# Attention pass: preparing the segment-start rows of the next chunk ahead of time, across the scalar and tensor queues

A Trainium2 kernel in raw Bass, reviewed for correctness before it was run.

## The reference

~~~python
import numpy as np
import jax
import jax.numpy as jnp
def _softmax(x, axis=-1):
    return jax.nn.softmax(x, axis=axis)
def _gelu(x):
    return jax.nn.gelu(x, approximate=True)
def _silu(x):
    return jax.nn.silu(x)
def _sigmoid(x):
    return jax.nn.sigmoid(x)
def _layernorm(x, axis=-1, eps=1e-05):
    m = jnp.mean(x, axis=axis, keepdims=True)
    v = jnp.var(x, axis=axis, keepdims=True)
    return (x - m) / jnp.sqrt(v + eps)
def _scatter_add(tgt, idx, src, axis=0):
    return tgt.at[idx].add(src)
def _segment_sum(src, seg, n):
    return jax.ops.segment_sum(src, seg, n)
kernel_name = 'mk_gnn_ffn_d1_gnn_r32_b0f516'
def setup_inputs(seed: int=0):
    np.random.seed(seed)
    _w = jnp.asarray
    def _rec_inputs():
        import jax
        import jax.numpy as jnp
        _gk = jax.random.key(seed)
        x = -8.776e-05 + 1 * jax.random.normal(jax.random.fold_in(_gk, 1), (3125, 256), jnp.float32)
        _s = jax.random.randint(jax.random.fold_in(_gk, 2), (25000,), 0, 3125, jnp.int32)
        _d = jax.random.randint(jax.random.fold_in(_gk, 3), (25000,), 0, 3125, jnp.int32)
        _loop = jnp.arange(3125, dtype=jnp.int32)
        src = jnp.concatenate([_s, _d, _loop])
        dst = jnp.concatenate([_d, _s, _loop])
        _o = jnp.argsort(dst, stable=True)
        src = src[_o]
        dst = dst[_o]
        return (x, src, dst)
    x, src, dst = _rec_inputs()
    def _L0_gnn_setup():
        import jax, jax.numpy as jnp
        import numpy as np
        N = 625
        E = 10000
        HID = 256
        H = 4
        D = HID // H
        FF = 4 * HID
        def _layernorm(x, g, b, eps=1e-05):
            mu = jnp.mean(x, axis=-1, keepdims=True)
            var = jnp.var(x, axis=-1, keepdims=True)
            return (x - mu) * jax.lax.rsqrt(var + eps) * g + b
        def _transformer_conv(x, edge_index, Wq, bq, Wk, bk, Wv, bv, Wskip, bskip):
            src, dst = (edge_index[0], edge_index[1])
            n = x.shape[0]
            q = (x @ Wq + bq).reshape(n, H, D)
            k = (x @ Wk + bk).reshape(n, H, D)
            v = (x @ Wv + bv).reshape(n, H, D)
            qi = q[dst]
            kj = k[src]
            vj = v[src]
            alpha = jnp.sum(qi * kj, axis=-1) / jnp.sqrt(jnp.float32(D))
            m = jax.ops.segment_max(alpha, dst, num_segments=n)
            ex = jnp.exp(alpha - m[dst])
            denom = jax.ops.segment_sum(ex, dst, num_segments=n)
            a = ex / (denom[dst] + 1e-16)
            out = jax.ops.segment_sum(a[..., None] * vj, dst, num_segments=n)
            out = out.reshape(n, H * D)
            return out + x @ Wskip + bskip
        key = jax.random.key(seed)
        ks = jax.random.split(key, 20)
        w = lambda i, sh: jax.random.normal(ks[i], sh, dtype=jnp.float32) * 0.02
        return {'x': jax.random.normal(ks[0], (N, HID), dtype=jnp.float32), 'edge_index': jax.random.randint(ks[1], (2, E), 0, N, dtype=jnp.int64), 'Wq': w(2, (HID, HID)), 'bq': jnp.zeros((HID,), jnp.float32), 'Wk': w(3, (HID, HID)), 'bk': jnp.zeros((HID,), jnp.float32), 'Wv': w(4, (HID, HID)), 'bv': jnp.zeros((HID,), jnp.float32), 'Wskip': w(5, (HID, HID)), 'bskip': jnp.zeros((HID,), jnp.float32), 'ln1_g': jnp.ones((HID,), jnp.float32), 'ln1_b': jnp.zeros((HID,), jnp.float32), 'W1': w(6, (HID, FF)), 'b1': jnp.zeros((FF,), jnp.float32), 'W2': w(7, (FF, HID)), 'b2': jnp.zeros((HID,), jnp.float32), 'ln2_g': jnp.ones((HID,), jnp.float32), 'ln2_b': jnp.zeros((HID,), jnp.float32)}
    _L0_gnn_all = _L0_gnn_setup()
    _L0_gnn_in = {k: v for k, v in _L0_gnn_all.items() if k in ('Wq', 'bq', 'Wk', 'bk', 'Wv', 'bv', 'Wskip', 'bskip', 'ln1_g', 'ln1_b', 'W1', 'b1', 'W2', 'b2', 'ln2_g', 'ln2_b')}
    del _L0_gnn_all
    def _L0_ffn_setup():
        import jax, jax.numpy as jnp
        import numpy as np
        BN_EPS = 0.001
        def _bn(h, g, b, m, v):
            return g * (h - m) * jax.lax.rsqrt(v + BN_EPS) + b
        key = jax.random.key(seed)
        ks = jax.random.split(key, 8)
        B, F, Df = (256, 64, 256)
        E, H, D = (8, 256, 256)
        s1 = 1.0 / np.sqrt(Df)
        s2 = 1.0 / np.sqrt(H)
        return {'x': jax.random.normal(ks[0], (B, F, Df), jnp.float32), 'Wr': jax.random.normal(ks[1], (Df, E), jnp.float32) * s1, 'br': jnp.zeros((E,), jnp.float32), 'W1': jax.random.normal(ks[2], (E, Df, H), jnp.float32) * s1, 'b1': jnp.zeros((E, H), jnp.float32), 'g1': jnp.ones((E, H), jnp.float32), 'be1': jnp.zeros((E, H), jnp.float32), 'm1': jnp.zeros((E, H), jnp.float32), 'v1': jnp.ones((E, H), jnp.float32), 'W2': jax.random.normal(ks[3], (E, H, H), jnp.float32) * s2, 'b2': jnp.zeros((E, H), jnp.float32), 'g2': jnp.ones((E, H), jnp.float32), 'be2': jnp.zeros((E, H), jnp.float32), 'm2': jnp.zeros((E, H), jnp.float32), 'v2': jnp.ones((E, H), jnp.float32), 'Wo': jax.random.normal(ks[4], (E, H, D), jnp.float32) * s2, 'bo': jnp.zeros((E, D), jnp.float32)}
    _L0_ffn_all = _L0_ffn_setup()
    _L0_ffn_in = {k: v for k, v in _L0_ffn_all.items() if k in ('Wr', 'br', 'W1', 'b1', 'g1', 'be1', 'm1', 'v1', 'W2', 'b2', 'g2', 'be2', 'm2', 'v2', 'Wo', 'bo')}
    del _L0_ffn_all
    return {'x': x, 'src': src, 'dst': dst, 'L0_gnn_Wq': _L0_gnn_in['Wq'], 'L0_gnn_bq': _L0_gnn_in['bq'], 'L0_gnn_Wk': _L0_gnn_in['Wk'], 'L0_gnn_bk': _L0_gnn_in['bk'], 'L0_gnn_Wv': _L0_gnn_in['Wv'], 'L0_gnn_bv': _L0_gnn_in['bv'], 'L0_gnn_Wskip': _L0_gnn_in['Wskip'], 'L0_gnn_bskip': _L0_gnn_in['bskip'], 'L0_gnn_ln1_g': _L0_gnn_in['ln1_g'], 'L0_gnn_ln1_b': _L0_gnn_in['ln1_b'], 'L0_gnn_W1': _L0_gnn_in['W1'], 'L0_gnn_b1': _L0_gnn_in['b1'], 'L0_gnn_W2': _L0_gnn_in['W2'], 'L0_gnn_b2': _L0_gnn_in['b2'], 'L0_gnn_ln2_g': _L0_gnn_in['ln2_g'], 'L0_gnn_ln2_b': _L0_gnn_in['ln2_b'], 'L0_ffn_Wr': _L0_ffn_in['Wr'], 'L0_ffn_br': _L0_ffn_in['br'], 'L0_ffn_W1': _L0_ffn_in['W1'], 'L0_ffn_b1': _L0_ffn_in['b1'], 'L0_ffn_g1': _L0_ffn_in['g1'], 'L0_ffn_be1': _L0_ffn_in['be1'], 'L0_ffn_m1': _L0_ffn_in['m1'], 'L0_ffn_v1': _L0_ffn_in['v1'], 'L0_ffn_W2': _L0_ffn_in['W2'], 'L0_ffn_b2': _L0_ffn_in['b2'], 'L0_ffn_g2': _L0_ffn_in['g2'], 'L0_ffn_be2': _L0_ffn_in['be2'], 'L0_ffn_m2': _L0_ffn_in['m2'], 'L0_ffn_v2': _L0_ffn_in['v2'], 'L0_ffn_Wo': _L0_ffn_in['Wo'], 'L0_ffn_bo': _L0_ffn_in['bo']}
def reference(x, src, dst, L0_gnn_Wq, L0_gnn_bq, L0_gnn_Wk, L0_gnn_bk, L0_gnn_Wv, L0_gnn_bv, L0_gnn_Wskip, L0_gnn_bskip, L0_gnn_ln1_g, L0_gnn_ln1_b, L0_gnn_W1, L0_gnn_b1, L0_gnn_W2, L0_gnn_b2, L0_gnn_ln2_g, L0_gnn_ln2_b, L0_ffn_Wr, L0_ffn_br, L0_ffn_W1, L0_ffn_b1, L0_ffn_g1, L0_ffn_be1, L0_ffn_m1, L0_ffn_v1, L0_ffn_W2, L0_ffn_b2, L0_ffn_g2, L0_ffn_be2, L0_ffn_m2, L0_ffn_v2, L0_ffn_Wo, L0_ffn_bo):
    import jax
    import jax.numpy as jnp
    def _L0_gnn_ref(x, edge_index, Wq, bq, Wk, bk, Wv, bv, Wskip, bskip, ln1_g, ln1_b, W1, b1, W2, b2, ln2_g, ln2_b):
        import jax, jax.numpy as jnp
        import numpy as np
        N = 625
        E = 10000
        HID = 256
        H = 4
        D = HID // H
        FF = 4 * HID
        def _layernorm(x, g, b, eps=1e-05):
            mu = jnp.mean(x, axis=-1, keepdims=True)
            var = jnp.var(x, axis=-1, keepdims=True)
            return (x - mu) * jax.lax.rsqrt(var + eps) * g + b
        def _transformer_conv(x, edge_index, Wq, bq, Wk, bk, Wv, bv, Wskip, bskip):
            src, dst = (edge_index[0], edge_index[1])
            n = x.shape[0]
            q = (x @ Wq + bq).reshape(n, H, D)
            k = (x @ Wk + bk).reshape(n, H, D)
            v = (x @ Wv + bv).reshape(n, H, D)
            qi = q[dst]
            kj = k[src]
            vj = v[src]
            alpha = jnp.sum(qi * kj, axis=-1) / jnp.sqrt(jnp.float32(D))
            m = jax.ops.segment_max(alpha, dst, num_segments=n)
            ex = jnp.exp(alpha - m[dst])
            denom = jax.ops.segment_sum(ex, dst, num_segments=n)
            a = ex / (denom[dst] + 1e-16)
            out = jax.ops.segment_sum(a[..., None] * vj, dst, num_segments=n)
            out = out.reshape(n, H * D)
            return out + x @ Wskip + bskip
        x_new = _transformer_conv(x, edge_index, Wq, bq, Wk, bk, Wv, bv, Wskip, bskip)
        h = _layernorm(x + x_new, ln1_g, ln1_b)
        ffn = jax.nn.gelu(h @ W1 + b1, approximate=False) @ W2 + b2
        return _layernorm(h + ffn, ln2_g, ln2_b)
    def _L0_ffn_ref(x, Wr, br, W1, b1, g1, be1, m1, v1, W2, b2, g2, be2, m2, v2, Wo, bo):
        import jax, jax.numpy as jnp
        import numpy as np
        BN_EPS = 0.001
        def _bn(h, g, b, m, v):
            return g * (h - m) * jax.lax.rsqrt(v + BN_EPS) + b
        feat = jnp.mean(x, axis=0)
        w = jax.nn.softmax(feat @ Wr + br, axis=-1)
        h = jnp.einsum('bfd,edh->bfeh', x, W1) + b1
        h = jax.nn.relu(_bn(h, g1, be1, m1, v1))
        h = jnp.einsum('bfeh,ehk->bfek', h, W2) + b2
        h = jax.nn.relu(_bn(h, g2, be2, m2, v2))
        y = jnp.einsum('bfeh,ehd->bfed', h, Wo) + bo
        return jnp.einsum('bfed,fe->bfd', y, w)
    edge_index = jnp.stack([src, dst])
    x = x + _L0_gnn_ref(_layernorm(x, axis=-1), edge_index, L0_gnn_Wq, L0_gnn_bq, L0_gnn_Wk, L0_gnn_bk, L0_gnn_Wv, L0_gnn_bv, L0_gnn_Wskip, L0_gnn_bskip, L0_gnn_ln1_g, L0_gnn_ln1_b, L0_gnn_W1, L0_gnn_b1, L0_gnn_W2, L0_gnn_b2, L0_gnn_ln2_g, L0_gnn_ln2_b)
    x = x + _L0_ffn_ref(_layernorm(x, axis=-1)[None], L0_ffn_Wr, L0_ffn_br, L0_ffn_W1, L0_ffn_b1, L0_ffn_g1, L0_ffn_be1, L0_ffn_m1, L0_ffn_v1, L0_ffn_W2, L0_ffn_b2, L0_ffn_g2, L0_ffn_be2, L0_ffn_m2, L0_ffn_v2, L0_ffn_Wo, L0_ffn_bo)[0]
    return x
_drawn_inputs = setup_inputs
def setup_inputs(seed=0):
    import zlib
    import numpy as np
    out = dict(_drawn_inputs(seed))
    spreads = {'L0_gnn_bq': (0.0, 0.8),
     'L0_gnn_bk': (0.0, 0.8),
     'L0_gnn_bv': (0.0, 0.1),
     'L0_gnn_bskip': (0.0, 0.1),
     'L0_gnn_ln1_g': (1.0, 0.2),
     'L0_gnn_ln1_b': (0.0, 0.1),
     'L0_gnn_b1': (0.0, 0.448),
     'L0_gnn_b2': (0.0, 0.1),
     'L0_gnn_ln2_g': (1.0, 0.2),
     'L0_gnn_ln2_b': (0.0, 0.1),
     'L0_ffn_br': (0.0, 0.45),
     'L0_ffn_b1': (0.0, 0.612),
     'L0_ffn_g1': (1.0, 0.592),
     'L0_ffn_be1': (0.0, 0.626),
     'L0_ffn_m1': (0.0, 0.605),
     'L0_ffn_v1': (1.0, 0.6),
     'L0_ffn_b2': (0.0, 0.439),
     'L0_ffn_g2': (1.0, 0.565),
     'L0_ffn_be2': (0.0, 0.457),
     'L0_ffn_m2': (0.0, 0.45),
     'L0_ffn_v2': (1.0, 0.6),
     'L0_ffn_bo': (0.0, 0.328)}
    factors = {'L0_gnn_Wq': 8.0, 'L0_gnn_Wk': 8.0}
    for name, (base, spread) in spreads.items():
        noise = np.random.default_rng([zlib.crc32(name.encode()), seed]).standard_normal(out[name].shape)
        drawn = base * np.exp(spread * noise) if base else spread * noise
        out[name] = jnp.asarray(drawn.astype(out[name].dtype))
    for name, factor in factors.items():
        out[name] = (out[name] * factor).astype(out[name].dtype)
    return out
~~~

## The kernel before

This version passed the check below.

Parts that the change does not touch are left out, as marked.

~~~python
from contextlib import ExitStack
import concourse.bass as bass
from concourse import mybir
F32 = mybir.dt.float32
BF16 = mybir.dt.bfloat16
F32R = mybir.dt.float32r
I32 = mybir.dt.int32
ALU = mybir.AluOpType
ACT = mybir.ActivationFunctionType
AX = mybir.AxisListType
P = 128
N, HID, E = 3125, 256, 53125
H, D = 4, 64
FF = 4 * HID
NB, BP = 25, 128
NPAD = NB * BP
FULL = N // BP
REST = N - FULL * BP
KC = HID // P
LT = 2
TL = LT * P
TILES = (E + TL - 1) // TL
TG, TP = 2, TILES // 2
STEPS = TILES + NB - 1
CP = 8
C = STEPS // CP
SG, SP_ = 2, STEPS // 2
W = LT * CP
CR = 4
RING = CR * CP
R = H * W
HW_ = D + 1
HALFW = H * HW_
KVW = 2 * HALFW
NEG = -1.0e30
FAR = 8192.0
PV_LAG = CP + 6
SUM_LAG = CP + 8
ADD_LAG = SUM_LAG + 1
LATE = STEPS - SUM_LAG + 1
NQ, NA, NO = 4, 2, 4
FC = FF // P
CW = 4 * BP
CH = [3, 4, 4, 4, 4, 3, 3]
NC = len(CH)
NPT = NC * FC
S_LAG = 2
NE = 8
XP = [(0, 4), (4, 12), (12, 20), (20, NB)]
EV = TP // 16 * 16
PARTS = [(0, REST // 16 * 16), (REST // 16 * 16, REST)]
RC = -(-REST // 8) * 8
SGRP = [(0, 4), (4, 8), (8, 12), (12, 16), (16, 20), (20, NB)]
KVB = 4
QEARLY = 9
NP = 2 * NE
NJ = NE * NC
LATE_X = {(0, 0): NC - 2, (0, 1): NC - 2, (3, 0): NC - 1, (3, 1): NC - 1}
LATE_R = {2: NC - 2, 5: NC - 1}
NBA = NB - CH[-1] - CH[-2]
BIAS = NC + 2
LG_AT = [g + 2 * (g >= NC - 2) for g in range(NC)]
LG_DONE = (NC, NC + 4)
LN_EPS = 1e-5
BN_EPS = 1e-3
SCALE = float(D) ** -0.5
def held(eng, turn):
    eng.sem_inc(turn, 1)
def project(nc, ctx, io, keep):
    c = ExitStack()
    with c:
        def sb(name, shape, dt=F32):
            return c.enter_context(nc.sbuf_tensor(name, shape, dt))
        def pb(name, shape):
            return c.enter_context(nc.psum_tensor(name, shape, F32))
        def sem(name):
            return ctx.enter_context(nc.semaphore(name))
# ... lines 78 to 131 left out
        s_srcI, s_dstR, s_edge = sem("s_srcI"), sem("s_dstR"), sem("s_edge")
        ident, iotaF, iotaP, one = keep["ident"], keep["iotaF"], keep["iotaP"], keep["one"]
        ones = keep["ones"]
        acc, wqs, bqs, onesr = keep["acc"], keep["wqs"], keep["bqs"], keep["onesr"]
# ... lines 136 to 141 left out
        PART = TG * TL
        LAST = (TP - 1) * PART
# ... lines 144 to 147 left out
        AT_COUNT, AT_TILES, AT_TABLES, AT_ROWS = 4, 6, 15, 17
        AT_RECORDS, AT_FIRSTS, AT_INDEX, AT_RELATIVE, AT_PLACES, AT_ENDS = 2, 5, 7, 13, 16, 18
# ... lines 150 to 262 left out
        def _(pe):
            def rows(t):
# ... lines 265 to 267 left out
                for k in range(KC):
                    last = nc.tensor.transpose(psT[t % 2][:, k * P:(k + 1) * P], xn[:, t % 4, k * P:(k + 1) * P], ident[:, :])
                last.then_inc(s_tr, 1)
            def products(t):
# ... lines 272 to 281 left out
            for t in range(NB):
# ... lines 283 to 297 left out
                if t == AT_TABLES:
                    pe.wait_ge(s_mins, 3 * LT)
                    for k in range(3):
                        for l in range(LT):
                            for g in range(SG):
                                a = drel[:, g, l * P:(l + 1) * P] if k == 1 else grec[:, g, k * TL + l * P:k * TL + (l + 1) * P]
                                at = l * STEPS + g * SP_
                                last = nc.tensor.transpose(psX[k][:, at:at + SP_], a, ident[0:SP_, 0:SP_])
                    last.then_inc(s_tabpe, 1)
                if t == AT_ROWS:
                    pe.wait_ge(s_srcI, 2)
                    pe.wait_ge(s_dstR, 3)
                    for k, ps in ((0, psX[2]), (1, psX[0]), (2, psX[1])):
                        for l in range(LT):
                            for g in range(SG):
                                at = l * STEPS + g * SP_
                                last = nc.tensor.matmul(ps[0:1, at:at + SP_], mins[:, k, l, g:g + 1], ident[0:SP_, 0:SP_],
                                                        start=True, stop=True)
                    last.then_inc(s_tabpe, 1)
        @block.vector
        def _(dve):
# ... lines 319 to 322 left out
            dve.wait_ge(s_const, 3)
            nc.vector.tensor_scalar(ident[:, :], iotaF[:, :], iotaP[:, 0:1], None, ALU.is_equal).then_inc(s_const, 1)
            def stats(t):
                nc.vector.bn_stats(st[:, t, :], xs[:, t, :]).then_inc(s_st, 1)
# ... lines 327 to 384 left out
            def query_rows():
                dve.wait_ge(s_wqs, 32)
                for k in range(KC):
                    a = HID + k * P
                    nc.vector.tensor_tensor(wqs[:, k, a:a + P], wqs[:, k, a:a + P], ident[:, :], ALU.add)
                dve.wait_ge(s_bqs, 64)
                nc.vector.tensor_copy(bqs[:, :], bqf[:, :]).then_inc(s_const, 1)
# ... lines 392 to 454 left out
(V_ALPHA, V_F1, V_CARRY, V_INH, V_CIN, V_F2, V_B1, V_BACK, V_IV, V_FD, V_FMIN, V_OH0, V_NEXT, V_BIN, V_G,
 V_DIFF, V_FAC) = range(1, 18)
NV = 17
(T_IN, T_TAIL, T_CARRY, T_HEAD, T_IV, T_OUT, T_FAC) = range(1, 8)
NT = 7
def attend(nc, ctx, io, keep):
    c = ExitStack()
    with c:
        def sb(name, shape, dt=F32):
            return c.enter_context(nc.sbuf_tensor(name, shape, dt))
        def pb(name, shape):
            return c.enter_context(nc.psum_tensor(name, shape, F32))
        def sem(name):
            return ctx.enter_context(nc.semaphore(name))
        ident, iotaF, iotaP, one = keep["ident"], keep["iotaF"], keep["iotaP"], keep["one"]
        q3, acc, brow = keep["q3"], keep["acc"], keep["brow"]
        wqs, bqs, onesr = keep["wqs"], keep["bqs"], keep["onesr"]
        s_kvo, s_drel = keep["s_kvo"], keep["s_drel"]
        dstR, valN = keep["dstR"], keep["valN"]
        ring = sb("ring", [P, W, CR + 1, HALFW])
        stc = sb("stc", [P, 2, H, W])
        ohT = [sb(f"ohT{b}", [BP, W * P], BF16) for b in range(2)]
        noh = sb("noh", [BP, CR])
# ... lines 478 to 480 left out
        alpha = sb("alpha", [P, 2, H, W])
        alm = sb("alm", [P, H, W])
        dif = sb("dif", [P, H, W])
        nrow = sb("nrow", [R, P])
# ... lines 485 to 493 left out
        inh = sb("inh", [1, H, W])
        fd = sb("fd", [1, H])
        fm = sb("fm", [1, H])
        fx = sb("fx", [1, H])
        fac = sb("fac", [BP, H])
        qst = sb("qst", [BP, 2, 2 * HID])
        psQ = [pb(f"psQ{b}", [P, 512]) for b in range(NQ)]
        psA = [pb(f"psA{b}", [P, 512]) for b in range(NA)]
        psM = pb("psM", [P, 512])
        psR = pb("psR", [P, 512])
        tails = psR[0:1, 0:H * (W + 1)].rearrange("p (h w) -> p h w", h=H)
        heads = psR[0:1, 256:256 + H * (W + 1)].rearrange("p (h w) -> p h w", h=H)
        GM = 264
        s_set = sem("s_set")
        s_stc = sem("s_stc")
        s_kv = [sem(f"s_kv{k}") for k in range(CP)]
        s_bc = [sem(f"s_bc{b}") for b in range(2)]
        s_oht, s_noh = sem("s_oht"), sem("s_noh")
        s_qe, s_prod, s_alpha = sem("s_qe"), sem("s_prod"), sem("s_alpha")
        s_mv, s_mp = sem("s_maxv"), sem("s_maxp")
        s_nrow, s_exp, s_fx, s_resc = sem("s_nrow"), sem("s_exp"), sem("s_fx"), sem("s_rescaled")
        s_pvd = sem("s_pv_dve")
        s_pv, s_oh, s_ohp, s_agg, s_acc = sem("s_pv"), sem("s_oh"), sem("s_oh_pool"), sem("s_agg"), sem("s_acc")
        s_qp, s_qhi, s_qr1, s_qmid, s_qlo = sem("s_qp"), sem("s_qhi"), sem("s_qr1"), sem("s_qmid"), sem("s_qlo")
        s_qres, s_zero = sem("s_qres"), sem("s_zero")
        s_reso = [sem(f"s_reso{b}") for b in range(2)]
        s_w1, s_row, s_hvd, s_res = sem("t_w1"), sem("t_row"), sem("t_hvd"), sem("t_res")
        keep.update(s_w1=s_w1, s_row=s_row, s_hvd=s_hvd, s_res=s_res)
        res_v = io["res"].rearrange("(t p) d -> p t d", p=BP)
        drel_row = io["drel"].rearrange("s l -> (s l)")
        block = c.enter_context(nc.Block())
        def walk(at):
            for place in range(STEPS + ADD_LAG):
                at(place // RING, place % RING, place < RING)
        def live(i, j, fresh, lag=0):
            return 0 <= RING * i + j - lag < STEPS
        def staged(i, j, fresh):
            return live(i, j - j % CP, fresh, CP)
        def onehot(b, k):
            if b < STEPS - NO:
                return oh[:, b % RING % NO, k, :]
            n = b - (STEPS - NO)
            return prod[:, n // 2, (n % 2) * LT * BP + k * BP:(n % 2) * LT * BP + (k + 1) * BP]
        def shared(i, j):
            return RING * i + j >= STEPS
        @block.sync
        def _(sp):
            def fetch(cc, par, fresh):
                if not fresh:
                    sp.wait_ge(s_qe, CP * (cc - 1))
                    sp.wait_ge(s_noh, cc - 1)
                sp.dma_start(ohT[par][:, :], drel_row[bass.ds(cc * (W * P), W * P)].partition_broadcast(BP)
                             ).then_inc(s_bc[par], 16)
            def store(t):
                sp.wait_ge(s_qres, t + 1)
                sp.dma_start(res_v[:, t, :], qst[:, t % 2, HID:2 * HID]).then_inc(s_reso[t % 2], 16)
            sp.wait_ge(s_drel, 16)
            fetch(0, 0, True)
            fetch(1, 1, True)
            for t in range(QEARLY + CP):
                store(t)
            fetch(2, 0, False)
            for t in range(QEARLY + CP, NB):
                store(t)
            fetch(3, 1, False)
            sp.wait_ge(s_qp, NB)
            for b in range(2):
                sp.wait_ge(s_reso[b], 16 * len(range(b, NB, 2)))
            sp.dma_start(wqs[:, :, :].rearrange("p k (t d) -> p (k t) d", d=HID)[:, 0:CH[0], :], res_v[:, 0:CH[0], :]).then_inc(s_res, 16)
            sp.dma_start(keep["gf"][:, :, :].rearrange("p (k q) n -> p k (q n)", k=KC),
                         io["L0_gnn_W1"].rearrange("(k p) n -> p k n", p=P)).then_inc(s_w1, 16)
            for n, a in (("g1b", "ln1_g"), ("be1", "ln1_b")):
                sp.dma_start(keep[n][:, :], io["L0_gnn_" + a].partition_broadcast(BP)).then_inc(s_row, 16)
            sp.dma_start(keep["b2f"][0:2, :], io["L0_gnn_b2"].partition_broadcast(2)).then_inc(s_row, 16)
            sp.dma_start(keep["b1r"][:, :], io["L0_gnn_b1"].rearrange("(c p) -> c p", p=P)).then_inc(s_row, 16)
            sp.dma_start(io["roots"].rearrange("l (q b) -> q l b", b=16), keep["vf"][:, :, :]).then_inc(s_hvd, 16)
            for cc in range(CR, C):
                fetch(cc, cc % 2, False)
            for b in range(2):
                sp.wait_ge(s_reso[b], 16 * len(range(b, NB, 2)))
        @block.gpsimd
        def _(pool):
            def at(i, j, fresh):
                if not live(i, j, fresh):
                    return
                step = RING * i + j
                if fresh and j == 0:
                    for b in range(KVB):
                        pool.wait_ge(s_kvo[b], 16 * len(range(b, NB, KVB)))
                if not (fresh and j < CP):
                    pool.wait_ge(s_prod, step - CP + 1)
                if not (fresh and j < RING - CP):
                    pool.wait_ge(s_agg, step - (RING - CP) + 1)
                for k in range(LT):
                    nc.gpsimd.indirect_dma_start(
                        out=ring[:, LT * (j % CP) + k, j // CP:j // CP + 2, :].rearrange("p t e -> p (t e)"),
                        out_offset=None, in_=io["kv"],
                        in_offset=bass.IndirectOffsetOnAxis(ap=keep["srcI"][:, LT * step + k:LT * step + k + 1], axis=0)
                    ).then_inc(s_kv[j % CP], 16)
            walk(at)
            for b in range(LATE, STEPS):
                if b < STEPS - NO:
                    pool.wait_ge(s_agg, b - NO + 1)
                else:
                    pool.wait_ge(s_alpha, STEPS)
                for k in range(LT):
                    last = nc.gpsimd.tensor_scalar(onehot(b, k), iotaF[:, 0:BP], dstR[:, LT * b + k:LT * b + k + 1],
                                                   None, ALU.is_equal)
                last.then_inc(s_ohp, 1)
        @block.scalar
        def _(act):
            def project_out(t):
                act.wait_ge(s_qp, t + 1)
                if t >= 2:
                    act.wait_ge(s_qlo, t - 1)
                    act.wait_ge(s_reso[t % 2], 16 * (t // 2))
                nc.scalar.activation(qst[:, t % 2, :], psA[t % NA][:, :], ACT.Copy).then_inc(s_qres, 1)
                act.wait_ge(s_qres, t + 1)
                nc.scalar.activation(q3[:, 0, t, :], qst[:, t % 2, 0:HID], ACT.Copy).then_inc(s_qhi, 1)
                nc.scalar.activation(acc[:, t, 0:HID].rearrange("p (k n) -> p k n", k=KC),
                                     iotaF[:, :].unsqueeze(1).broadcast_to([P, KC, P]), ACT.Copy, scale=0.0).then_inc(s_zero, 1)
                act.wait_ge(s_qr1, t + 1)
                nc.scalar.activation(q3[:, 1, t, :], qst[:, t % 2, 0:HID], ACT.Copy).then_inc(s_qmid, 1)
            def starts(m, par):
                nc.scalar.activation(stc[:, par, :, :], keep["startN"][:, bass.ds(W * m, W)].unsqueeze(1).broadcast_to([P, H, W]),
                                     ACT.Copy).then_inc(s_stc, 1)
            for t in range(QEARLY):
                project_out(t)
            def at(i, j, fresh):
                if fresh and QEARLY + j < NB:
                    project_out(QEARLY + j)
                m = CR * i + j // CP - 1
                jj = j % CP
                if staged(i, j, fresh):
                    if jj == 0:
                        starts(m, (j // CP - 1) % 2)
                        act.wait_ge(s_mp, NT * m + T_IN)
                        nc.scalar.activation(nrow[:, 0:P], psM[0:R, P:2 * P], ACT.Copy).then_inc(s_nrow, 1)
                    if jj == 6:
                        act.wait_ge(s_mv, NV * m + V_FMIN)
                        nc.scalar.activation(fx[:, :], fm[:, :], ACT.Exp, scale=SCALE).then_inc(s_fx, 1)
                        act.wait_ge(s_mv, NV * m + V_DIFF)
                        out = ring[:, :, (j // CP - 1) % CR, :].rearrange("p w (h e) -> p h w e", h=H)[:, :, :, D]
                        nc.scalar.activation(out, dif[:, :, :], ACT.Exp, scale=SCALE).then_inc(s_exp, 1)
                if live(i, j, fresh, PV_LAG):
                    sj = (j - PV_LAG) % RING
                    bc = CR * i + (j - PV_LAG) // CP
                    act.wait_ge(s_exp, bc + 1)
                    for k in range(LT if shared(i, j) is False else 1):
                        for h in range(H):
                            row = ring[:, LT * (sj % CP) + k, sj // CP, h * HW_:(h + 1) * HW_]
                            last = nc.scalar.activation(row[:, 0:D], row[:, 0:D], ACT.Copy, scale=row[:, D:HW_])
                    last.then_inc(s_pv, 1)
            walk(at)
        @block.tensor
        def _(pe):
            def expand(i, j, fresh):
                step, cc, par, jj = RING * i + j, CR * i + j // CP, j // CP % 2, j % CP
                if jj == 0:
                    pe.wait_ge(s_oht, cc + 1)
                if fresh and j < NB:
                    pe.wait_ge(s_qlo, j + 1)
                if not (fresh and j < NQ):
                    pe.wait_ge(s_prod, step - NQ + 1)
                blk = nc.tensor.value_load(brow[0:1, bass.ds(step, 1)], min_val=0, max_val=NB - 1)
                for k in range(LT):
                    w = LT * jj + k
                    for part in range(3):
                        last = nc.tensor.matmul(psQ[j % NQ][:, k * HID:(k + 1) * HID], ohT[par][:, w * P:(w + 1) * P],
                                                q3[:, part, bass.ds(blk, 1), :].rearrange("p a d -> p (a d)"),
                                                start=(part == 0), stop=(part == 2))
                last.then_inc(s_qe, 1)
            def rest(i, j, fresh):
                m = CR * i + j // CP - 1
                mpar = (j // CP - 1) % 2
                jj = j % CP if staged(i, j, fresh) else None
                if live(i, j, fresh, SUM_LAG):
                    b = RING * i + j - SUM_LAG
                    sj = (j - SUM_LAG) % RING
                    pe.wait_ge(s_pv, b + 1)
                    if b >= STEPS - PV_LAG:
                        pe.wait_ge(s_pvd, b - (STEPS - PV_LAG) + 1)
                    if b < LATE:
                        pe.wait_ge(s_oh, b + 1)
                    else:
                        pe.wait_ge(s_ohp, b - LATE + 1)
                    if fresh and j == SUM_LAG:
                        pe.wait_ge(s_qres, NB)
                    if not (fresh and j < SUM_LAG + NA):
                        pe.wait_ge(s_acc, b - NA + 1)
                    for k in range(LT):
                        last = nc.tensor.matmul(psA[sj % NA][0:BP, 0:HALFW], onehot(b, k),
                                                ring[:, LT * (sj % CP) + k, sj // CP, :], start=(k == 0), stop=(k == LT - 1))
                    last.then_inc(s_agg, 1)
                if jj == 0:
                    pe.wait_ge(s_mv, NV * m + V_ALPHA)
                    pe.wait_ge(s_stc, m + 1)
                    nc.tensor.transpose(psM[0:R, 0:P], alm[:, :, :].rearrange("p h w -> p (h w)"), ident[:, :])
                    nc.tensor.transpose(psM[0:R, P:2 * P], stc[:, mpar, :, :].rearrange("p h w -> p (h w)"),
                                        ident[:, :]).then_inc(s_mp, 1)
                if jj == 1:
                    pe.wait_ge(s_mv, NV * m + V_F1)
                    nc.tensor.matmul(tails[:, :, 1:W + 1], F1[:, P - 1:P], ident[0:R, 0:R], start=True, stop=True).then_inc(s_mp, 1)
                if jj == 2:
                    pe.wait_ge(s_mv, NV * m + V_INH)
                    nc.tensor.matmul(psR[0:R, 128:129], inh[:, :, :].rearrange("p h w -> p (h w)"), one[0:1, 0:1],
                                     start=True, stop=True).then_inc(s_mp, 1)
                if jj == 3:
                    pe.wait_ge(s_mv, NV * m + V_B1)
                    nc.tensor.matmul(heads[:, :, 0:W], B1[:, 0:1], ident[0:R, 0:R], start=True, stop=True).then_inc(s_mp, 1)
                if jj == 4:
                    pe.wait_ge(s_mv, NV * m + V_FD)
                    nc.tensor.matmul(psR[0:R, 384:385], iv[:, :, :].rearrange("p h w -> p (h w)"), one[0:1, 0:1],
                                     start=True, stop=True).then_inc(s_mp, 1)
                if jj == 5:
                    pe.wait_ge(s_mv, NV * m + V_G)
                    nc.tensor.transpose(psM[:, GM:GM + R], Gm[:, :], ident[0:R, 0:R]).then_inc(s_mp, 1)
                if jj == 6:
                    pe.wait_ge(s_fx, m + 1)
                    pe.wait_ge(s_mv, NV * m + V_DIFF)
                    nc.tensor.matmul(psM[0:BP, 400:400 + H], oh0[:, :], fx[:, :], start=True, stop=True).then_inc(s_mp, 1)
            def project(t):
                if t >= NA:
                    pe.wait_ge(s_qres, t - NA + 1)
                for k in range(KC):
                    nc.tensor.matmul(psA[t % NA][:, :], acc[:, t, k * P:(k + 1) * P], wqs[:, k, :], start=(k == 0), stop=False)
                nc.tensor.matmul(psA[t % NA][:, :], onesr[:, :], bqs[:, :], start=False, stop=True).then_inc(s_qp, 1)
            for t in range(QEARLY):
                project(t)
            def at(i, j, fresh):
                if live(i, j, fresh):
                    expand(i, j, fresh)
                if fresh and QEARLY + j < NB:
                    project(QEARLY + j)
                if j > 0:
                    rest(i, j - 1, fresh)
                elif not fresh:
                    rest(i - 1, RING - 1, False)
            walk(at)
        @block.vector
        def _(dve):
            nc.vector.memset(psM[0:R, 2 * P:2 * P + 1], 0.0).then_inc(s_set, 1)
            nc.vector.memset(tails, NEG).then_inc(s_set, 1)
            nc.vector.memset(heads, NEG).then_inc(s_set, 1)
            dve.wait_ge(s_set, 3)
            def build(turn, cc, q):
                dve.wait_ge(s_bc[q % 2], 16 * turn + 16)
                nc.vector.tensor_scalar(ohT[q % 2][:, :], ohT[q % 2][:, :], iotaP[0:BP, 0:1], None, ALU.is_equal).then_inc(s_oht, 1)
                dve.wait_ge(s_oht, cc + 1)
                nc.vector.tensor_scalar(noh[:, q:q + 1], ohT[q % 2][:, 0:1], -1.0, 1.0, ALU.mult, ALU.add).then_inc(s_noh, 1)
            def remainder(t):
                dve.wait_ge(s_qhi, t + 1)
                nc.vector.tensor_tensor(qst[:, t % 2, 0:HID], qst[:, t % 2, 0:HID], q3[:, 0, t, :], ALU.subtract).then_inc(s_qr1, 1)
            def lowest(t):
                dve.wait_ge(s_qmid, t + 1)
                nc.vector.tensor_tensor(q3[:, 2, t, :], qst[:, t % 2, 0:HID], q3[:, 1, t, :], ALU.subtract).then_inc(s_qlo, 1)
            remainder(0)
            remainder(1)
            lowest(0)
            build(0, 0, 0)
            for t in range(2, QEARLY):
                remainder(t)
                lowest(t - 1)
            def maximum(i, j, part):
                m = CR * i + j // CP - 1
                mpar = (j // CP - 1) % 2
                mv, mp = NV * m, NT * m
                at = (j % CP, part)
                def seen(n):
                    dve.wait_ge(s_mv, mv + n)
                if at == (0, 0):
                    dve.wait_ge(s_alpha, CP * m + CP)
                    nc.vector.tensor_tensor(alm[:, :, :], alpha[:, mpar, :, :],
                                            valN[:, bass.ds(W * m, W)].unsqueeze(1).broadcast_to([P, H, W]), ALU.add).then_inc(s_mv, 1)
                if at == (1, 0):
                    dve.wait_ge(s_mp, mp + T_IN)
                    dve.wait_ge(s_nrow, m + 1)
                    nc.vector.tensor_tensor_scan(out=F1[:, :], data0=nrow[:, 0:P], data1=psM[0:R, 0:P], initial=NEG,
                                                 op0=ALU.add, op1=ALU.max).then_inc(s_mv, 1)
                if at == (2, 1):
                    dve.wait_ge(s_mp, mp + T_TAIL)
                    nc.vector.tensor_tensor_scan(out=carry[:, :, :].rearrange("p h w -> p (h w)"),
                                                 data0=keep["fwd"][:, bass.ds(m, 1), :, :].rearrange("p c h w -> p (c h w)"),
                                                 data1=tails.rearrange("p h w -> p (h w)"),
                                                 initial=NEG, op0=ALU.add, op1=ALU.max).then_inc(s_mv, 1)
                if at == (2, 2):
                    seen(V_CARRY)
                    nc.vector.tensor_copy(inh[:, :, :], carry[:, :, 0:W]).then_inc(s_mv, 1)
                if at == (3, 0):
                    dve.wait_ge(s_mp, mp + T_CARRY)
                    nc.vector.tensor_copy(cin[:, :], psR[0:R, 128:129]).then_inc(s_mv, 1)
                if at == (3, 1):
                    seen(V_CIN)
                    nc.vector.tensor_tensor_scan(out=F2[:, :], data0=nrow[:, 0:P], data1=psM[0:R, 0:P], initial=cin[:, 0:1],
                                                 op0=ALU.add, op1=ALU.max).then_inc(s_mv, 1)
                if at == (3, 2):
                    seen(V_F2)
                    nc.vector.tensor_tensor_scan(out=B1[:, ::-1], data0=psM[0:R, P + 1:2 * P + 1][:, ::-1], data1=F2[:, ::-1], initial=NEG,
                                                 op0=ALU.add, op1=ALU.max).then_inc(s_mv, 1)
                if at == (4, 1):
                    dve.wait_ge(s_mp, mp + T_HEAD)
                    nc.vector.tensor_tensor_scan(out=back[:, :, :].rearrange("p h w -> p (h w)")[:, ::-1],
                                                 data0=keep["bwd"][:, bass.ds(m, 1), :, :].rearrange("p c h w -> p (c h w)"),
                                                 data1=heads.rearrange("p h w -> p (h w)")[:, ::-1],
                                                 initial=NEG, op0=ALU.add, op1=ALU.max).then_inc(s_mv, 1)
                if at == (4, 2):
                    seen(V_BACK)
                    nc.vector.tensor_tensor(iv[:, :, :], back[:, :, 1:W + 1],
                                            keep["nxt"][:, bass.ds(m, 1), :].broadcast_to([1, H, W]), ALU.add).then_inc(s_mv, 1)
                    nc.vector.tensor_tensor(fd[:, :], tails[:, :, 0], back[:, :, 0], ALU.subtract).then_inc(s_mv, 1)
                if at == (5, 0):
                    seen(V_FD)
                    nc.vector.tensor_scalar(fm[:, :], fd[:, :], 0.0, None, ALU.min).then_inc(s_mv, 1)
                    nc.vector.tensor_scalar(oh0[:, :], iotaF[0:1, 0:BP], dstR[0:1, bass.ds(W * m, 1)], None,
                                            ALU.is_equal).then_inc(s_mv, 1)
                    dve.wait_ge(s_mp, mp + T_IV)
                    nc.vector.tensor_copy(tails[:, :, 0], carry[:, :, W]).then_inc(s_mv, 1)
                    nc.vector.tensor_copy(bin_[:, :], psR[0:R, 384:385]).then_inc(s_mv, 1)
                if at == (5, 1):
                    seen(V_BIN)
                    nc.vector.tensor_tensor_scan(out=Gm[:, ::-1], data0=psM[0:R, P + 1:2 * P + 1][:, ::-1], data1=F2[:, ::-1],
                                                 initial=bin_[:, 0:1], op0=ALU.add, op1=ALU.max).then_inc(s_mv, 1)
                if at == (6, 0):
                    dve.wait_ge(s_mp, mp + T_OUT)
                    nc.vector.tensor_tensor(dif[:, :, :], alm[:, :, :], psM[:, GM:GM + R].rearrange("p (h w) -> p h w", h=H),
                                            ALU.subtract).then_inc(s_mv, 1)
                if at == (7, 0):
                    dve.wait_ge(s_mp, mp + T_FAC)
                    at_noh = (j // CP - 1) % CR
                    nc.vector.tensor_scalar(fac[:, :], psM[0:BP, 400:400 + H], noh[:, at_noh:at_noh + 1], None,
                                            ALU.add).then_inc(s_mv, 1)
            def at(i, j, fresh):
                step = RING * i + j
                cc, q, jj = CR * i + j // CP, j // CP, j % CP
                now = staged(i, j, fresh)
                if live(i, j, fresh, ADD_LAG):
                    b = step - ADD_LAG
                    blk = nc.vector.value_load(brow[0:1, bass.ds(b, 1)], min_val=0, max_val=NB - 1)
                if live(i, j, fresh):
                    dve.wait_ge(s_kv[jj], 16 * LT * (cc + 1))
                    dve.wait_ge(s_qe, step + 1)
                    if not (fresh and j < 2):
                        dve.wait_ge(s_alpha, step - 1)
                    nc.vector.tensor_tensor(prod[:, j % 2, :].rearrange("p (k d) -> p k d", k=LT),
                                            psQ[j % NQ][:, :].rearrange("p (k d) -> p k d", k=LT),
                                            ring[:, LT * jj:LT * jj + LT, q + 1, 0:HID], ALU.mult).then_inc(s_prod, 1)
                if now:
                    maximum(i, j, 0)
                if shared(i, j) and live(i, j, fresh, PV_LAG):
                    bp = step - PV_LAG
                    sp_ = (j - PV_LAG) % RING
                    dve.wait_ge(s_exp, bp // CP + 1)
                    row = ring[:, LT * (sp_ % CP) + 1, sp_ // CP, :].rearrange("p (h e) -> p h e", h=H)
                    nc.vector.tensor_tensor(row[:, :, 0:D], row[:, :, 0:D], row[:, :, D:HW_].broadcast_to([P, H, D]),
                                            ALU.mult).then_inc(s_pvd, 1)
# ... lines 849 to 880 left out
                if (j - ADD_LAG + 1) % CP == 0 and live(i, j, fresh, ADD_LAG - 1):
                    br = step - ADD_LAG + 1
                    m = CR * i + (j - ADD_LAG + 1) // CP
                    blk = nc.vector.value_load(brow[0:1, bass.ds(br, 1)], min_val=0, max_val=NB - 1)
                    dve.wait_ge(s_mv, NV * m + V_FAC)
                    if fresh and j < ADD_LAG:
                        dve.wait_ge(s_zero, NB)
# ... lines 888 to 892 left out
def tail(nc, ctx, io, keep):
    c = ExitStack()
    with c:
        def sb(name, shape, dt=F32):
            return c.enter_context(nc.sbuf_tensor(name, shape, dt))
        def pb(name, shape):
            return c.enter_context(nc.psum_tensor(name, shape, F32))
        def sem(name):
            return ctx.enter_context(nc.semaphore(name))
        ident, iotaF, iotaP, acc, scT = keep["ident"], keep["iotaF"], keep["iotaP"], keep["acc"], keep["scT"]
        xh = sb("xh", [P, KC, NPAD], F32R)
        xl = sb("xl", [P, KC, NPAD], F32R)
# ... lines 905 to 985 left out
        T_USES = [("T", 0, 0), ("T", 0, 1), ("b1",)]
# ... lines 987 to 993 left out
        TX_USES = [u for u in T_USES if u[0] in "TX"]
        TD_USES = [u for u in T_USES if u[0] not in "TX"]
        O_USES = [("S", g, b) for g in range(NC) for b in range(len(banks(g)))]
        NS = len(O_USES)
# ... lines 998 to 1001 left out
        F_USES = [("F", p, 0) for p in range(NPT)] + [("L1", 0, m) for m in range(KC)]
        LOWS = list(F_USES)
# ... lines 1004 to 1236 left out
        def _(pe):
# ... lines 1238 to 1254 left out
            def columns(kind, g, k):
# ... lines 1256 to 1258 left out
                for u in range(size(g)):
                    last = nc.tensor.transpose(psT[:, u * BP:(u + 1) * BP], src[:, u, k * P:(k + 1) * P], ident[0:BP, 0:BP])
                last.then_inc(s_pt, 1)
            def router(g):
# ... lines 1263 to 1275 left out
            def weights_across(g):
                bank_free(("wT", g))
                for u in range(size(g)):
                    last = nc.tensor.transpose(psT[0:NE, u * BP:(u + 1) * BP], wt[:, first(g) + u, :], ident[0:BP, 0:BP])
                last.then_inc(s_pt, 1)
            def hidden_first(p):
# ... lines 1282 to 1366 left out
            def keep_busy(n):
                for _ in range(n):
                    nc.tensor.matmul(psF[3][:, :].rearrange("p (a n) -> p a n", a=4), ident[:, :],
                                     iotaF[:, :].unsqueeze(1).broadcast_to([P, 4, P]), start=True, stop=True)
            keep_busy(7)
# ... lines 1372 to 1374 left out
            pe.wait_ge(s_row, 64)
            nc.tensor.transpose(psT[:, 0:FC], b1r[:, :], ident[0:FC, 0:FC]).then_inc(s_pt, 1)
            keep_busy(2)
            for p in range(NPT):
# ... lines 1379 to 1384 left out
                if m == 4 and g == 1:
                    bank_free(("sc",))
                    pe.wait_ge(s_sc, 6)
                    for k in range(4):
                        last = nc.tensor.transpose(psT[:, k * NP:(k + 1) * NP], sc[:, k, :], ident[0:NP, 0:NP])
                    last.then_inc(s_pt, 1)
                if m in (5, 6) and g + 1 < NC:
# ... lines 1392 to 1665 left out
def build(nc, io):
    io = dict(io)
    io["kv"] = nc.dram_tensor("kv_rows", [NPAD, KVW], F32, kind="Internal").ap()
    io["roots"] = nc.dram_tensor("variance_roots", [2, NE * HID], F32, kind="Internal").ap()
    io["res"] = nc.dram_tensor("residual", [NPAD, HID], F32, kind="Internal").ap()
    io["rec"] = nc.dram_tensor("tile_records", [TILES, 3 * TL], F32, kind="Internal").ap()
    io["drel"] = nc.dram_tensor("step_destinations", [STEPS, TL], BF16, kind="Internal").ap()
    with ExitStack() as ctx:
        keep = {}
        def sb(stack, name, shape, dt=F32):
            keep[name] = stack.enter_context(nc.sbuf_tensor("k_" + name, shape, dt))
        sb(ctx, "ident", [P, P])
        sb(ctx, "iotaF", [P, P])
        sb(ctx, "iotaP", [P, 1])
# ... lines 1680 to 1706 left out
_INS = ["x", "src", "dst"] + ["L0_gnn_" + n for n in (
    "Wq", "bq", "Wk", "bk", "Wv", "bv", "Wskip", "bskip", "ln1_g", "ln1_b", "W1", "b1", "W2", "b2", "ln2_g", "ln2_b")] + [
    "L0_ffn_" + n for n in ("Wr", "br", "W1", "b1", "g1", "be1", "m1", "v1", "W2", "b2", "g2", "be2", "m2", "v2", "Wo", "bo")]
def kernel(**inputs):
# ... lines 1711 to 1716 left out
    for name in _INS:
        a = _np.ascontiguousarray(inputs[name])
        arrays[f"in_{name}"] = a
        io[name] = nc.dram_tensor(f"in_{name}", a.shape, _mybir.dt.from_np(a.dtype), kind="ExternalInput").ap()
    io["out"] = nc.dram_tensor("out_0", (N, HID), _mybir.dt.float32, kind="ExternalOutput").ap()
# ... lines 1722 to 1725 left out
~~~

## The change

The segmented maximum of each eight-step chunk needs the segment-start marks transposed into `psM[0:R, P:2 * P]` and copied to `nrow`. The change takes that work off the chunk's critical path. The scalar engine fills `stc` one chunk early, the tensor engine transposes it at `jj == 6` of the chunk before, and `nrow` is copied as soon as that chunk's factor matmul has completed. Only the `alm` transpose then stands between the masked scores and the first scan.

~~~diff
--- before.py
+++ after.py
@@ -625,11 +625,16 @@
                 m = CR * i + j // CP - 1
                 jj = j % CP
                 if staged(i, j, fresh):
                     if jj == 0:
-                        starts(m, (j // CP - 1) % 2)
-                        act.wait_ge(s_mp, NT * m + T_IN)
+                        if m == 0:
+                            starts(0, 0)
+                            act.wait_ge(s_mp, T_IN)
+                        else:
+                            act.wait_ge(s_mp, NT * (m - 1) + T_FAC)
                         nc.scalar.activation(nrow[:, 0:P], psM[0:R, P:2 * P], ACT.Copy).then_inc(s_nrow, 1)
+                        if m + 1 < C:
+                            starts(m + 1, (m + 1) % 2)
                     if jj == 6:
                         act.wait_ge(s_mv, NV * m + V_FMIN)
                         nc.scalar.activation(fx[:, :], fm[:, :], ACT.Exp, scale=SCALE).then_inc(s_fx, 1)
                         act.wait_ge(s_mv, NV * m + V_DIFF)
@@ -662,11 +667,13 @@
                         last = nc.tensor.matmul(psQ[j % NQ][:, k * HID:(k + 1) * HID], ohT[par][:, w * P:(w + 1) * P],
                                                 q3[:, part, bass.ds(blk, 1), :].rearrange("p a d -> p (a d)"),
                                                 start=(part == 0), stop=(part == 2))
                 last.then_inc(s_qe, 1)
+            def marks(m):
+                pe.wait_ge(s_stc, m + 1)
+                nc.tensor.transpose(psM[0:R, P:2 * P], stc[:, m % 2, :, :].rearrange("p h w -> p (h w)"), ident[:, :])
             def rest(i, j, fresh):
                 m = CR * i + j // CP - 1
-                mpar = (j // CP - 1) % 2
                 jj = j % CP if staged(i, j, fresh) else None
                 if live(i, j, fresh, SUM_LAG):
                     b = RING * i + j - SUM_LAG
                     sj = (j - SUM_LAG) % RING
@@ -686,12 +693,13 @@
                                                 ring[:, LT * (sj % CP) + k, sj // CP, :], start=(k == 0), stop=(k == LT - 1))
                     last.then_inc(s_agg, 1)
                 if jj == 0:
                     pe.wait_ge(s_mv, NV * m + V_ALPHA)
-                    pe.wait_ge(s_stc, m + 1)
-                    nc.tensor.transpose(psM[0:R, 0:P], alm[:, :, :].rearrange("p h w -> p (h w)"), ident[:, :])
-                    nc.tensor.transpose(psM[0:R, P:2 * P], stc[:, mpar, :, :].rearrange("p h w -> p (h w)"),
-                                        ident[:, :]).then_inc(s_mp, 1)
+                    if m == 0:
+                        marks(0)
+                    else:
+                        pe.wait_ge(s_nrow, m + 1)
+                    nc.tensor.transpose(psM[0:R, 0:P], alm[:, :, :].rearrange("p h w -> p (h w)"), ident[:, :]).then_inc(s_mp, 1)
                 if jj == 1:
                     pe.wait_ge(s_mv, NV * m + V_F1)
                     nc.tensor.matmul(tails[:, :, 1:W + 1], F1[:, P - 1:P], ident[0:R, 0:R], start=True, stop=True).then_inc(s_mp, 1)
                 if jj == 2:
@@ -708,10 +716,12 @@
                 if jj == 5:
                     pe.wait_ge(s_mv, NV * m + V_G)
                     nc.tensor.transpose(psM[:, GM:GM + R], Gm[:, :], ident[0:R, 0:R]).then_inc(s_mp, 1)
                 if jj == 6:
+                    pe.wait_ge(s_mv, NV * m + V_DIFF)
+                    if m + 1 < C:
+                        marks(m + 1)
                     pe.wait_ge(s_fx, m + 1)
-                    pe.wait_ge(s_mv, NV * m + V_DIFF)
                     nc.tensor.matmul(psM[0:BP, 400:400 + H], oh0[:, :], fx[:, :], start=True, stop=True).then_inc(s_mp, 1)
             def project(t):
                 if t >= NA:
                     pe.wait_ge(s_qres, t - NA + 1)
~~~

## The check

The check is the build for the chip, then a run in the instruction-level simulator with its race detector on. The run must end, and the outputs must be finite and agree with the reference within bounds. The ways it can end:

A. it passes
B. a data race: two accesses to the same memory (SBUF, PSUM or DRAM) that nothing orders, a PSUM bank conflict among them
C. a semaphore race: a wait that different increments can meet, or an increment or clear that is not ordered with a wait and can change what the wait sees
D. deadlock or hang: instructions wait on each other for ever, whether the build finds the cycle, the simulator stops, or the run times out
E. NaN or inf turns up in an output or on the way
F. wrong values: finite, but they differ from the reference by more than the check allows
G. a read of memory that was never written or still holds another tile's data, or an access out of bounds
H. the build refuses the kernel: no space, an operand or instruction that the hardware rules do not allow, or a check of the builder such as low-precision accumulation
I. the chip stops the program with an error

## The review, before the run

The sizes are W = 16, R = 64, TILES = 208, STEPS = 232 and C = 29. `walk` is a Python loop, so every `m` is a constant.

**Counts.** `s_mp` still rises 7 times per chunk. At `jj == 0` only the `alm` transpose increments it, and `marks` never does. `s_stc` gets `starts(0)` and then `starts(m + 1)` under `m + 1 < C`, which is 29 in all. `marks(m)` waits for `m + 1`. Chunk 28 issues neither `starts(29)` nor `marks(29)`, and the `startN` slice ends at column 464. Each of these semaphores has one incrementing engine. Safe.

**Deadlock.** PE at `jj == 6` of chunk m needs `s_stc >= m + 2`. ACT supplies that at `jj == 0` of chunk m, after T_FAC of chunk m-1. PE at `jj == 0` needs `s_nrow >= m + 1`, which also depends on T_FAC of chunk m-1, earlier in PE order. Chunk 0 keeps the old T_IN handshake. No cycle.

**`stc` slots.** `starts(m + 1)` overwrites the parity read by `marks(m - 1)`. That transpose precedes T_FAC of chunk m-2 (T_IN of chunk 0 when m is 1), and ACT has waited for T_FAC of chunk m-1. Safe.

**`nrow` reuse.** The F1 and F2 scans of chunk m-1 precede V_DIFF, which PE awaits before the T_FAC that ACT awaits. Safe.

**`psM[0:R, P:2P]` reuse.** `marks(m + 1)` follows `pe.wait_ge(s_mv, NV * m + V_DIFF)`. V_DIFF is 16, after V_B1 and V_G, the last scans that read the marks. ACT's read is covered because F1 waited on `s_nrow`. The zero column 256 is untouched. Later matmuls in the bank clear written-bits but not data. Safe.

**Visibility of `marks`.** It carries no increment, but the following factor matmul does, and PE completes in order. The old pair of transposes relied on the same thing.

**PE writes against readers of the `psM` bank.** Between V_DIFF and T_FAC nobody reads the bank, so `marks` is alone. The `alm` transpose waits for V_ALPHA, which follows the DVE factor read in DVE order. It also waits for `s_nrow`, which ends ACT's read. That second wait serves only bank separation, because the columns differ. Safe.

**ACT read against DVE read of the `psM` bank.** This is the doubtful place. At `(7, 0)` DVE executes `dve.wait_ge(s_mp, mp + T_FAC)` and reads `psM[0:BP, 400:400 + H]`. ACT, for the next chunk, now executes `act.wait_ge(s_mp, NT * (m - 1) + T_FAC)` and reads `psM[0:R, P:2 * P]`. Both waits are met by the same increment, so neither read orders the other.

ACT's only other waits on the way are `s_exp`, which is its own, plus `s_qp`, `s_qlo`, `s_reso`, `s_qr1` and its own `s_qres` in the first sixteen places. From the third chunk on, nothing connects V_FAC of the previous chunk to the `nrow` copy. Before the change, ACT waited for the new chunk's T_IN. That implied V_ALPHA and hence the earlier V_FAC.

The two reads use disjoint columns, but both lie in one 2 KiB bank and share partitions 0 to 63. The Trainium skill's page "PSUM — Partial Sum Buffer" says two different engines on one bank and quadrant collide, two reads included. An ACT wait on V_FAC of the previous chunk would close it.

By time the reads may well miss each other. After V_DIFF, ACT has the exponent and two rounds of eight scalings before `nrow`, while DVE reaches `fac` after about one step. A detector working from ordering would report the pair if it covers read against read. One that needs a write on one side would stay silent.

**Numerics and shapes.** The marks, scans and operands are the same values as before. There is no new dtype, allocation or instruction form.

The `nrow` copy against the `fac` read deserves the least trust.

Chances: A 0.42, B 0.50, C 0.02, D 0.02, E 0.005, F 0.015, G 0.01, H 0.005, I 0.005.

Forecast: B

## The result

The version failed with a data race.

~~~text
PsumBankConflict: PSUM bank conflict (core 0): DVE READ(psM) and the earlier Activation READ(psM) both use PSUM bank 6, partitions 0-31, and nothing orders them: the earlier instruction is Activation instruction #237 and engine DVE is only synchronized with Activation instructions through #219. Two engines may not access one 2048-byte PSUM bank within the same 32-partition quadrant at the same time, reads included and whether or not their bytes overlap (here partitions 0-63 on Activation and 0-127 on DVE): the bank is one single-ported RAM per partition and the hardware does not arbitrate. On trn2 the NEFF runs to completion and NRT reports TRAINIUM_NC_ERROR_TYPE_PSUM_COLLISION (NRT_EXEC_COMPLETED_WITH_ERR, code 1004), a colliding read can return corrupted data and a colliding Activation or DVE write is mostly dropped; measured for every pairing of a PE write, an Activation read or write and a DVE read or write in one block, clean across quadrants and across banks. Order the two with a semaphore wait, or put them on different banks. (neuron-cc's scheduler fences such pairs, in a pass concourse does not run; Tile serializes the accesses to each PSUM bank.)
Prior Instruction I-3161 : ACT Activation wait:S[s_maxp]>=14 out=[dt.float32@nrow_set:[[128, 64], [1, 128]]] in=[dt.float32@psM_set+128:[[512, 64], [1, 128]], 0, 1, 0] func=ActivationFunctionType.Copy  update:S[s_nrow]++1
Current Instruction I-15494 : DVE TensorScalarPtr wait:S[s_maxp]>=14 out=[dt.float32@fac_set:[[4, 128], [1, 4]]] in=[dt.float32@psM_set+400:[[512, 128], [1, 4]], dt.float32@noh_set+1:[[4, 128], [1, 1]]] op0=AluOpType.add reverse0=False op1=AluOpType.bypass reverse1=False apply_transpose=False is_tensor_scalar_addr=False is_scalar_tensor_tensor=False is_tensor_tensor_scan=False negate_second_output=False  update:S[s_maxv]++1
~~~

## The repair

A later version passed the same check. Against the failing version:

~~~diff
--- before.py
+++ after.py
@@ -624,19 +624,19 @@
                     project_out(QEARLY + j)
                 m = CR * i + j // CP - 1
                 jj = j % CP
                 if staged(i, j, fresh):
                     if jj == 0:
                         if m == 0:
                             starts(0, 0)
                             act.wait_ge(s_mp, T_IN)
                         else:
-                            act.wait_ge(s_mp, NT * (m - 1) + T_FAC)
+                            act.wait_ge(s_mv, NV * (m - 1) + V_FAC)
                         nc.scalar.activation(nrow[:, 0:P], psM[0:R, P:2 * P], ACT.Copy).then_inc(s_nrow, 1)
                         if m + 1 < C:
                             starts(m + 1, (m + 1) % 2)
                     if jj == 6:
                         act.wait_ge(s_mv, NV * m + V_FMIN)
                         nc.scalar.activation(fx[:, :], fm[:, :], ACT.Exp, scale=SCALE).then_inc(s_fx, 1)
                         act.wait_ge(s_mv, NV * m + V_DIFF)
                         out = ring[:, :, (j // CP - 1) % CR, :].rearrange("p w (h e) -> p h w e", h=H)[:, :, :, D]
                         nc.scalar.activation(out, dif[:, :, :], ACT.Exp, scale=SCALE).then_inc(s_exp, 1)
~~~

## Why

**The fault.** The change replaced ACT's wait before the `nrow` copy. For every chunk after the first it now reads:

`act.wait_ge(s_mp, NT * (m - 1) + T_FAC)`

The copy that follows reads `psM[0:R, P:2 * P]`. DVE reads the same bank in `maximum` at `(7, 0)` of chunk m-1. It reads `psM[0:BP, 400:400 + H]` after `dve.wait_ge(s_mp, mp + T_FAC)`, where `mp` is `NT * m` in DVE's own chunk count. Both waits are met by the same increment from the factor matmul, so PE releases both readers at once and neither waits for the other.

**The numbers in the message.** Both instructions carry `s_maxp >= 14`.
- For ACT, 7 * (m - 1) + 7 = 14 gives m = 2.
- For DVE, 7 * 1 + 7 = 14 gives chunk 1. That agrees with `noh_set+1`, because `at_noh` is 1 there.
- The input offsets are 128 (`P`) and 400, columns of the one bank that holds `psM`. It is bank 6, since `psQ` and `psA` take the six before it.

**"Synchronized with Activation instructions through #219".** DVE learns of ACT through the factor matmul, which waits for `s_fx`, so its knowledge ends at the `fx` exponential of chunk 1. After that ACT issues the `dif` exponential, then the scalings of places 22 and 23 (LT * H = 8 each), then the `nrow` copy. That is 1 + 16 + 1 = 18 instructions, and 219 + 18 = 237. The count takes each wait as part of its instruction, as the message prints them.

**Before the change.** ACT waited for T_IN of the new chunk. PE reached that increment only after V_ALPHA of the new chunk, which DVE raises after V_FAC of the previous one. The ordering against the `fac` read was a by-product of the wait that was moved.

**The repair.** One line changes: the wait becomes `act.wait_ge(s_mv, NV * (m - 1) + V_FAC)`.
- V_FAC is 17 and NV is 17, so it is the last `s_mv` increment of the chunk, and it sits on the `fac` instruction itself. For m = 2 the wait is for 34. ACT now reads the bank only once DVE's read is finished.
- Nothing of the old wait is lost. DVE waits for T_FAC before `fac`, so V_FAC still implies that `marks` has landed and that the scans are done with `nrow`.
- No cycle arises. DVE's `fac` needs T_FAC of chunk m-1, which needs `s_fx` from ACT at `jj == 6` of that chunk, earlier in ACT's order.

The line adds a real order between the two reads. It is a cure, and it does not just quiet the detector. The rest of the change (`marks`, the early `starts`, the `s_nrow` wait on PE and the new order at `jj == 6`) is unchanged in the version that passed.

**Not settled.** Chunk 1's copy against chunk 0's `fac` has the same pair of waits but was not the pair reported. The likely reason is `project_out(24)` at place 15, where ACT waits for `s_qr1`. DVE's side of that lies in lines left out. Whether the two reads overlap in time is not shown, nor is what the later wait costs.

## On a chip

It can do harm on a chip: the Trainium skill's "PSUM — Partial Sum Buffer" reports that a ScalarE read and a VectorE read overlapping in one bank and quadrant raise `PSUM_COLLISION`, with status 1004, and mostly return wrong data, even at disjoint columns. The tool message says much the same: code 1004, and a colliding read that can return corrupted data. Whether these two reads do overlap on a given run is not shown; nothing in the code keeps them apart.

## The review in hindsight

The review was right. The deciding step was to compare the two waits on either side of the bank: "Both waits are met by the same increment, so neither read orders the other." It then checked ACT's remaining waits, noted that the old T_IN wait had implied the earlier V_FAC, and placed the gap "From the third chunk on". The message agrees, since 14 on the ACT side is m = 2. The wait it proposed, V_FAC of the previous chunk, is the line of the repair.

One guess is not borne out. The review supposed that "DVE reaches `fac` after about one step" while ACT still had two rounds of scalings to do. The message names ACT's read as the earlier of the two, though it prints no times. The guess did not change the forecast.

It also left open whether the detector covers read against read and gave a pass 0.42. The page it cited counts two reads in one bank and quadrant as a collision.

## What to carry to other kernels

When a wait is moved earlier to shorten a critical path, list every ordering the old wait carried by implication, not only the producer of the data now wanted. In PSUM, list the readers too: two engines reading disjoint columns of one bank and quadrant still need an order between them. Two consumers released by the same semaphore value are not ordered with each other by that value; where they need an order and nothing else gives it, have one wait on an increment attached to the other's read.
